# A change to a kernel

A Trainium2 kernel in raw Bass. Each change is traced through the code before it is run; then its result is given, and at the end why.

## The inputs

From the reference program:

~~~python
kernel_name = 'mk_flamingo_gated_d1_seqx_r4_434a43'
~~~

The reference program's inputs, by name, type and shape:

~~~text
x: float32 [2, 1024, 256]
ctx_1024: float32 [2, 64, 256]
mask_1x1xSxS2_fk1: float32 [1, 1, 1024, 64]
g_xattn: float32 [1]
g_ffn: float32 [1]
L0_xattn_Wq: float32 [256, 256]
L0_xattn_bq: float32 [256]
L0_xattn_Wk: float32 [256, 256]
L0_xattn_bk: float32 [256]
L0_xattn_Wv: float32 [256, 256]
L0_xattn_bv: float32 [256]
L0_xattn_Wo: float32 [256, 256]
L0_xattn_bo: float32 [256]
L0_ffn_W_fc: float32 [1024, 256]
L0_ffn_b_fc: float32 [1024]
L0_ffn_A_fc: float32 [16, 256]
L0_ffn_B_fc: float32 [1024, 16]
L0_ffn_W_proj: float32 [256, 1024]
L0_ffn_b_proj: float32 [256]
L0_ffn_A_proj: float32 [16, 1024]
L0_ffn_B_proj: float32 [256, 16]
~~~

## The kernel

This version passes the check below. Parts that the changes do not touch are left out, as marked.

~~~python
from contextlib import ExitStack
import concourse.bass as bass
from concourse import mybir
F32 = mybir.dt.float32
F32R = mybir.dt.float32r
BF16 = mybir.dt.bfloat16
ALU = mybir.AluOpType
ACT = mybir.ActivationFunctionType
AX_X = mybir.AxisListType.X
ABSMAX = bass.bass_isa.ReduceOp.absmax
P = 128
NEG = -1000000000.0
EPS = 1e-5
QMAX = 127.0
ROUNDER = 1.5 * 2.0**23
LORA_SCALING = 2.0
HIDDEN_SLOTS = 4
SHIFT_SLOTS = 4
LAG = 3
HIDDEN_TAIL = 4
EARLY = 2
EXP_AND_LN = "natural_log_exp_and_others"
def before_loop():
    return ([("biasT", 0), ("ctxT", 1), ("kT", 2), ("v", 3)]
            + [(("xT", k), 4 + k) for k in range(2)] + [(("q", m), m) for m in range(2)])
def weight_products():
    names = ("wfcT0", "wfcT1", "bfcT0", "bfcT1", "wprojT0", "wprojT1", "aT", "bprojT")
    return [(name, 6 + n % 2) for n, name in enumerate(names)]
def round_products(first, last):
    order = []
    if not first:
        order.append(("t2", 3))
    for u in range(8):
        order.append((("scores", u), u % 2))
        if u >= LAG:
            order.append((("shiftT", u - LAG), 2 + (u - LAG) % 2))
    order += [(("o", 0), 4), (("den", 0), 5)]
    order += [(("shiftT", u), 2 + u % 2) for u in range(8 - LAG, 8)]
    order += [(("o", 1), 4), (("den", 1), 5)]
    order += weight_products() if first else [(("down", t), 6 + t % 2) for t in range(4)]
    if not last:
        order += [(("xT", k), k) for k in range(2)]
    order += [(("proj", t), (4, 5, 2, 3)[t]) for t in range(4)]
    if not last:
        order += [(("q", m), m) for m in range(2)]
    order += [(("x2T", k), 4 + k) for k in range(2)] + [("lora1", 2)]
    order += [(("up", f), (6, 7, 0, 1, 4, 5, 6, 7)[f]) for f in range(8)]
    return order
def after_loop():
    return [("t2", 3)] + [(("down", t), (6, 7, 4, 5)[t]) for t in range(4)]
def flamingo_block(nc, x, ctx, mask, g_xattn, g_ffn, Wq, bq, Wk, bk, Wv, bv, Wo, bo,
                   W_fc, b_fc, A_fc, B_fc, W_proj, b_proj, A_proj, B_proj, out):
    NB, S, D = x.shape
    KC = ctx.shape[1]
    DH = 16
    H = D // DH
    F = W_fc.shape[0]
    R = A_fc.shape[0]
    KD = D // P
    HH = H // KD
    PAIRS = HH // 2
    HP = P // 2
    QUADS = H // 4
    FC = F // P
    T = 4
    N = T * P
    C = S // N
    CHUNKS = NB * C
    UNITS = KD * T
    SCORE_SCALE = float(DH) ** -0.5
    assert D == 256 and KC == 64 and C == 2 and NB * KC == P and F == 1024 and UNITS == 8 and 4 * DH == HP
    parts, bases, at = {}, {}, [0] * 8
    for name, order, times in (("before", before_loop(), 1), ("first", round_products(True, False), 1),
                               ("body", round_products(False, False), CHUNKS - 2),
                               ("last", round_products(False, True), 1), ("after", after_loop(), 1)):
        uses, place = [0] * 8, {}
        for key, bank in order:
# ... lines 78 to 81 left out
    def bank_of(part, key):
        return parts[part][key][0]
    def prior_uses(part, key, i=0):
        bank, use = parts[part][key]
        base, per_round = bases[part]
        if part == "body":
            return (i - 1) * per_round[bank] + (base[bank] + use)
        return base[bank] + use
    def nth(chunk, per_chunk, k=0):
        return chunk * per_chunk + (k + 1)
    with ExitStack() as stack:
        def sb(name, shape, dt=F32):
            return stack.enter_context(nc.sbuf_tensor(name, shape, dt))
        def sem(name):
            return stack.enter_context(nc.semaphore(name))
# ... lines 97 to 104 left out
        BIASES = KD + QUADS + FC
# ... lines 106 to 108 left out
        gates, gates_tanh = sb("gates", [P, 2]), sb("gates_tanh", [P, 2])
# ... lines 110 to 119 left out
        wprojT = sb("wprojT", [P, FC, D], F32R)
        wmax, wmax_all = sb("wmax", [P, 2]), sb("wmax_all", [P, 2])
        wscale, wscale_inv, lora_gain = sb("wscale", [P, 2]), sb("wscale_inv", [P, 2]), sb("lora_gain", [P, 2])
        ffn_gain = sb("ffn_gain", [P, 1])
        COPIES = 4
        LR = COPIES * R
        LOW = slice(LR // 2, LR)
        afc_sb = sb("afc_sb", [R, D])
# ... lines 128 to 130 left out
        aproj_sb = sb("aproj_sb", [R, F])
        aprojT = sb("aprojT", [P, FC, COPIES // 2, 2, R], F32R)
        bproj_lora, bproj_parts = sb("bproj_lora", [P, KD, R]), sb("bproj_parts", [P, 2, KD, COPIES, R], F32R)
        bprojT = sb("bprojT", [LR, 2, D], F32R)
# ... lines 135 to 145 left out
        probsT = sb("probsT", [P, KD, PAIRS, N])
        den_ln = sb("den_ln", [P, N])
        wfc_room = wfc_sb[:].rearrange("p f d -> p (f d)").rearrange("p (k n) -> p k n", n=N)
        oT, den_guess, den_fix = wfc_room[:, 0:KD], wfc_room[:, KD], wfc_room[:, KD + 1]
        x2T_hi, x2T_lo = sb("x2T_hi", [P, KD, N], F32R), sb("x2T_lo", [P, KD, N], F32R)
        t1, t2 = sb("t1", [LR, N], F32R), sb("t2", [LR, N], F32R)
        hidden = sb("hidden", [P, HIDDEN_SLOTS, N])
        weight_ints = hidden[:].rearrange("p s n -> p (s n)").bitcast(BF16)
        wfc_int = weight_ints[:, 0:FC * D].rearrange("p (f d) -> p f d", d=D)
        wproj_int = weight_ints[:, FC * D:2 * FC * D].rearrange("p (k f) -> p k f", f=F)
        h_hi, h_lo = sb("h_hi", [P, FC, N], F32R), sb("h_lo", [P, FC, N], F32R)
        ps = stack.enter_context(nc.psum_tensor("ps", [P, 8, 512], F32))
        bank_full = [sem(f"bank_full{k}") for k in range(8)]
        bank_free = [sem(f"bank_free{k}") for k in range(8)]
        ctx_loaded, k_loaded, v_loaded = sem("ctx_loaded"), sem("k_loaded"), sem("v_loaded")
        q_loaded, wo_loaded = sem("q_loaded"), sem("wo_loaded")
# ... lines 162 to 171 left out
        lora_gain_ready, lora_prepared = sem("lora_gain_ready"), sem("lora_prepared")
# ... lines 173 to 184 left out
        def wait_full(engine, part, key, i=0):
            engine.wait_ge(bank_full[bank_of(part, key)], prior_uses(part, key, i) + 1)
        def wait_read(engine, part, key, i=0):
            engine.wait_ge(bank_free[bank_of(part, key)], prior_uses(part, key, i) + 1)
        def bank(part, key):
            return ps[:, bank_of(part, key)]
        def freed(part, key):
            return bank_free[bank_of(part, key)]
# ... lines 193 to 214 left out
            def store(j):
                part = "body" if j + 1 < CHUNKS - 1 else "last" if j + 1 < CHUNKS else "after"
                for t in range(T):
                    wait_read(sp, part, ("down", t), j + 1)
                    sp.dma_start(out_tiles[j * T + t], out_sb[:, t]).then_inc(stored, 16)
# ... lines 220 to 228 left out
        def _(pool):
            steps = [0]
            def step(instruction):
                steps[0] += 1
                instruction.then_inc(pool_step, 1)
                pool.wait_ge(pool_step, steps[0])
# ... lines 235 to 250 left out
            def inverse_deviation(j, n):
                pool.wait_ge(moments_ready[n], nth(j, 1))
                nc.gpsimd.tensor_tensor(var_eps[:, n], moments[:, n, :, 1],
                                        epsilon[:].broadcast_to([P, T]), ALU.add).then_inc(var_eps_ready[n], 1)
                pool.wait_ge(var_eps_ready[n], nth(j, 1))
                nc.gpsimd.tensor_tensor(rstd[:, n], var_eps[:, n],
                                        minus_half[:].broadcast_to([P, T]), ALU.pow).then_inc(rstd_ready[n], 1)
            def add_gated_bias(dst, src, bias, ready, tiles=range(T)):
                for t in tiles:
                    last = nc.gpsimd.tensor_tensor(dst[:, t], src[:, t], bias[:], ALU.add)
                    if t == T - 1:
                        last.then_inc(ready, 1)
            def keys_low(e):
                nc.gpsimd.tensor_tensor(k_lo[:, e], kT_lo[:, :, e].unsqueeze(2).broadcast_to([P, QUADS, 4, KC]),
                                        quad_rows[:].unsqueeze(1).unsqueeze(3).broadcast_to([P, QUADS, 4, KC]),
                                        ALU.mult).then_inc(k_lo_ready, 1)
            def largest_weight(n):
                pool.wait_ge(wmax_ready, n + 1)
                nc.gpsimd.partition_all_reduce(wmax_all[:, n:n + 1], wmax[:, n:n + 1], P, ABSMAX)\
                    .then_inc(wmax_reduced, 1)
            def round_weights(n):
                flat = (wfc_sb, wproj_sb)[n][:].rearrange("p a d -> p (a d)")
                pool.wait_ge(wscale_ready, n + 1)
                nc.gpsimd.tensor_scalar(flat, flat, wscale_inv[:, n:n + 1], ROUNDER, ALU.mult, ALU.add)\
                    .then_inc(weights_rounded, 1)
            def prepare_lora():
                pool.wait_ge(lora_loaded, 16 * 4)
                pool.wait_ge(lora_gain_ready, 2)
                for n, a in enumerate((afc_sb, aproj_sb)):
                    nc.gpsimd.tensor_scalar(a[:], a[:], lora_gain[0:R, n:n + 1], 0.0, ALU.mult, ALU.add)
                bproj_copies = bproj_lora[:].unsqueeze(2).broadcast_to([P, KD, COPIES, R])
                bfc_copies = bfc_lora[:].unsqueeze(2).broadcast_to([P, FC, COPIES // 2, R])
                nc.gpsimd.tensor_scalar(bproj_parts[:, 0], bproj_copies, 1.0, 0.0, ALU.mult, ALU.add)
                step(nc.gpsimd.tensor_scalar(bfc_parts[:, :, :, 0], bfc_copies, 1.0, 0.0, ALU.mult, ALU.add))
                nc.gpsimd.tensor_tensor(bproj_parts[:, 1], bproj_copies, bproj_parts[:, 0].bitcast(F32), ALU.subtract)
                nc.gpsimd.tensor_tensor(bfc_parts[:, :, :, 1], bfc_copies, bfc_parts[:, :, :, 0].bitcast(F32),
                                        ALU.subtract).then_inc(lora_prepared, 1)
            inverse_deviation(0, 0)
            pool.wait_ge(consts_ready, 1)
            pool.wait_ge(kT_split, 2)
            keys_low(0)
            largest_weight(0)
            round_weights(0)
            def take_round(part, i):
                def shift(u):
                    slot = u % SHIFT_SLOTS
                    pool.wait_ge(max_ready, nth(i, UNITS, u))
                    nc.gpsimd.tensor_tensor(shifted[:, slot], shifted[:, slot],
                                            row_max[:, slot].unsqueeze(2).broadcast_to([P, HH, KC]), ALU.subtract)\
                        .then_inc(shifted_ready, 1)
                for u in range(UNITS):
                    shift(u)
                    if part == "first":
                        if u == 0:
                            pool.wait_ge(biases_gated, 1)
                        if u < T:
                            add_gated_bias(x2, x_sb, bo_gated, x_bo_ready, (u,))
                        if u == T:
                            largest_weight(1)
                if part == "first":
                    prepare_lora()
                if part != "last":
                    inverse_deviation(i + 1, 0)
                if part == "first":
                    round_weights(1)
                inverse_deviation(i, 1)
                if part == "first":
                    keys_low(1)
                if part != "first":
                    pool.wait_ge(stored, i * (16 * T))
                add_gated_bias(out_sb, x2, bproj_gated, x2_b_ready)
                for f in range(FC):
                    key = ("up", f)
                    pool.wait_ge(hidden_ready, nth(i, FC, f))
                    pool.sem_inc(freed(part, key), 1)
                    nc.gpsimd.tensor_scalar(h_hi[:, f], hidden[:, f % HIDDEN_SLOTS], 1.0, 0.0,
                                            ALU.mult, ALU.add).then_inc(h_hi_ready, 1)
                if part != "last":
                    pool.wait_ge(normed_ready[1], nth(i, T, T - 1))
                    add_gated_bias(x2, x_sb, bo_gated, x_bo_ready)
            take_round("first", 0)
# ... lines 332 to 335 left out
        def _(act):
            for v, row in ((bq, 0), (b_fc, KD + QUADS)):
                rows = v.rearrange("(k p) -> k p", p=P)
                act.dma_start(bias_rows[row:row + rows.shape[0], :], rows).then_inc(bias_loaded, 16)
            for n in range(2):
                act.dma_start(bias_rows[KD:KD + QUADS, n * HP:(n + 1) * HP],
# ... lines 342 to 351 left out
            act.sem_inc(freed("before", "biasT"), 1)
            wait_full(act, "before", "kT")
            for g in range(QUADS):
                last = nc.scalar.activation(kT[:, g], bank("before", "kT")[:, g * P:(g + 1) * P]
# ... lines 356 to 358 left out
            def normed_transposed(part, i):
                for k in range(KD):
                    key = ("xT", k)
                    wait_full(act, part, key, i)
                    nc.scalar.activation(xnT[:, k], bank(part, key), ACT.Copy).then_inc(freed(part, key), 1)
            def queries_high(part, i):
                for g in range(QUADS):
                    m, row = g // 2, g % 2 * HP
                    key = ("q", m)
                    if g % 2 == 0:
                        wait_full(act, part, key, i)
                    nc.scalar.activation(qT[0:HP, g], bank(part, key)[row:row + HP], ACT.Identity,
                                         bias=bq_cols[row:row + HP, m:m + 1]).then_inc(qhi_ready, 1)
            normed_transposed("before", 0)
            for n in range(2):
                for k in range(KD):
                    last = nc.scalar.activation(ctxT_twice[:, k, :, n], ctx_columns[:, k], ACT.Copy)
            last.then_inc(ctxT_twice_ready, 1)
            act.wait_ge(ctxT_twice_ready, 1)
            act.sem_inc(freed("before", "ctxT"), 1)
            queries_high("before", 0)
            act.wait_ge(gates_loaded, 32)
            nc.scalar.activation(gates_tanh[:], gates[:], ACT.Tanh).then_inc(gates_ready, 1)
            def t2_high(part, i):
                wait_full(act, part, "t2", i)
                nc.scalar.activation(t2[:], bank(part, "t2")[0:LR], ACT.Copy).then_inc(t2hi_ready, 1)
            def take_round(part, i):
                def exponentials(u):
                    m, t = u // T, u % T
                    key = ("shiftT", u)
                    wait_full(act, part, key, i)
                    nc.scalar.activation(probsT[:, m, :, t * P:(t + 1) * P],
                                         bank(part, key).rearrange("p (j n) -> p j n", j=PAIRS), ACT.Exp)\
                        .then_inc(freed(part, key), 1)
                def guess_inverse(m):
                    key = ("den", m)
                    wait_full(act, part, key, i)
                    nc.scalar.activation(den_ln[:], bank(part, key), ACT.Ln).then_inc(den_ln_ready, 1)
                    act.wait_ge(den_ln_ready, nth(i, KD, m))
                    if m == 1:
                        act.wait_ge(oT_ready, nth(i, KD, 0))
                    nc.scalar.activation(den_guess, den_ln[:], ACT.Exp, scale=-1.0).then_inc(den_guessed, 1)
                def unround_weights(n):
                    act.wait_ge(weights_clipped, n + 1)
                    nc.scalar.activation((wfc_int, wproj_int)[n], (wfc_sb, wproj_sb)[n][:], ACT.Copy, bias=-ROUNDER)\
                        .then_inc(wint_ready, 1)
# ... lines 405 to 407 left out
                for u in range(UNITS - LAG):
# ... lines 409 to 411 left out
                    if part == "first" and u == 2:
                        for n in range(2):
                            key = f"wfcT{n}"
                            wait_full(act, part, key)
                            nc.scalar.activation(wfcT[:, n], bank(part, key).bitcast(BF16), ACT.Copy)\
                                .then_inc(freed(part, key), 1)
                guess_inverse(0)
                for u in range(UNITS - LAG, UNITS):
                    exponentials(u)
                guess_inverse(1)
                if part == "first":
                    for n in range(2):
                        key = f"bfcT{n}"
                        wait_full(act, part, key)
                        nc.scalar.activation(bfcT[:, n * 512:(n + 1) * 512], bank(part, key)[0:LR], ACT.Copy)\
                            .then_inc(freed(part, key), 1)
                if part != "last":
                    normed_transposed(part, i)
                    if part == "first":
                        unround_weights(1)
                    queries_high(part, i)
                if part == "first":
                    for n in range(2):
                        key = f"wprojT{n}"
                        wait_full(act, part, key)
                        nc.scalar.activation(wprojT[:, n * FC // 2:(n + 1) * FC // 2],
                                             bank(part, key).bitcast(BF16).rearrange("p (f d) -> p f d", d=D),
                                             ACT.Copy).then_inc(freed(part, key), 1)
                    key = "bprojT"
                    wait_full(act, part, key)
                    nc.scalar.activation(bprojT[:], bank(part, key)[0:LR].rearrange("p (n d) -> p n d", n=2),
                                         ACT.Copy).then_inc(freed(part, key), 1)
                for k in range(KD):
                    key = ("x2T", k)
                    wait_full(act, part, key, i)
                    nc.scalar.activation(x2T_hi[:, k], bank(part, key), ACT.Copy).then_inc(x2hi_ready, 1)
                act.preload_act_table(ACT.Gelu)
                wait_full(act, part, "lora1", i)
                nc.scalar.activation(t1[:], bank(part, "lora1")[0:LR], ACT.Copy).then_inc(t1hi_ready, 1)
                for f in range(FC):
                    key = ("up", f)
                    wait_full(act, part, key, i)
                    act.wait_ge(h_split, nth(i, FC, f))
                    nc.scalar.activation(hidden[:, f % HIDDEN_SLOTS], bank(part, key), ACT.Gelu,
                                         bias=bfc_cols[:, f:f + 1], scale=wscale[:, 0:1]).then_inc(hidden_ready, 1)
            take_round("first", 0)
            with act.Fori(1, CHUNKS - 1) as i:
                take_round("body", i)
            take_round("last", CHUNKS - 1)
            t2_high("after", 0)
        @block.vector
        def _(dve):
            steps = [0]
            def step(instruction):
                steps[0] += 1
                instruction.then_inc(vector_step, 1)
                dve.wait_ge(vector_step, steps[0])
            def layernorm_stats(n, src, t):
                instruction = nc.vector.bn_stats(stats[:, n, t], src[:, t])
                if t == T - 1:
                    instruction.then_inc(stats_ready[n], 1)
            def layernorm_moments(n, j):
                dve.wait_ge(stats_ready[n], nth(j, 1))
                dve.sem_inc(stats_waited, 1)
                for t in range(T):
                    last = nc.vector.bn_aggr(moments[:, n, t], stats[:, n, t])
                last.then_inc(moments_ready[n], 1)
            def layernorm_apply(n, src, j):
                dve.wait_ge(moments_ready[n], nth(j, 1))
                dve.wait_ge(rstd_ready[n], nth(j, 1))
                for t in range(T):
                    nc.vector.tensor_scalar(normed[:, n, t], src[:, t], moments[:, n, t, 0:1], rstd[:, n, t:t + 1],
                                            ALU.subtract, ALU.mult).then_inc(normed_ready[n], 1)
            def queries_low(part, i, j, quads=range(QUADS)):
                for g in quads:
                    m, row = g // 2, g % 2 * HP
                    key = ("q", m)
                    dve.wait_ge(qhi_ready, nth(j, QUADS, g))
                    nc.vector.scalar_tensor_tensor(qT[HP:P, g], bank(part, key)[row:row + HP],
                                                   bq_cols[row:row + HP, m:m + 1], qT[0:HP, g].bitcast(F32),
                                                   ALU.add, ALU.subtract).then_inc(qT_ready, 1)
                    if g % 2:
                        dve.wait_ge(qT_ready, nth(j, QUADS, g))
                        dve.sem_inc(freed(part, key), 1)
# ... lines 496 to 509 left out
            dve.sem_inc(freed("before", "kT"), 1)
            dve.wait_ge(consts_ready, 1)
            def keys_high(e):
                nc.vector.tensor_tensor(k_hi[:, e],
                                        kT_hi[:, :, e].bitcast(F32).unsqueeze(2).broadcast_to([P, QUADS, 4, KC]),
                                        quad_rows[:].unsqueeze(1).unsqueeze(3).broadcast_to([P, QUADS, 4, KC]),
                                        ALU.mult).then_inc(k_hi_ready, 1)
            def largest_weights(n):
                dve.wait_ge((wfc_loaded, wproj_loaded)[n], 16)
                nc.vector.tensor_reduce(wmax[:, n:n + 1], (wfc_sb, wproj_sb)[n][:].rearrange("p a d -> p (a d)"), AX_X,
                                        ALU.max, apply_absolute_value=True).then_inc(wmax_ready, 1)
            def weight_scale(n):
                dve.wait_ge(wmax_reduced, n + 1)
                step(nc.vector.tensor_scalar(wscale[:, n:n + 1], wmax_all[:, n:n + 1], 1.0 / QMAX, None, ALU.mult))
                nc.vector.reciprocal(wscale_inv[:, n:n + 1], wscale[:, n:n + 1]).then_inc(wscale_ready, 1)
                dve.wait_ge(wscale_ready, n + 1)
                nc.vector.tensor_scalar(lora_gain[:, n:n + 1], wscale_inv[:, n:n + 1], LORA_SCALING, None, ALU.mult)\
                    .then_inc(lora_gain_ready, 1)
            keys_high(0)
            largest_weights(0)
            dve.wait_ge(mask_loaded, 16)
            step(nc.vector.tensor_scalar(mask_neg[:], mask_neg[:], NEG, None, ALU.mult))
            queries_low("before", 0, 0)
            weight_scale(0)
            dve.wait_ge(rows_loaded, 16 * 3)
            dve.wait_ge(gates_ready, 1)
            nc.vector.tensor_scalar(bo_gated[:], bo_gated[:], gates_tanh[:, 0:1], None, ALU.mult)
            nc.vector.tensor_scalar(bproj_gated[:], bproj_gated[:], gates_tanh[:, 1:2], None, ALU.mult)\
                .then_inc(biases_gated, 1)
            def read_a(part):
                wait_full(dve, part, "aT")
                src = bank(part, "aT")[:, 0:KD * R].rearrange("p (k r) -> p k r", k=KD)\
                    .unsqueeze(2).broadcast_to([P, KD, COPIES, R])
                src_proj = bank(part, "aT")[:, KD * R:(KD + FC) * R].rearrange("p (f r) -> p f r", f=FC)\
                    .unsqueeze(2).broadcast_to([P, FC, COPIES // 2, R])
                nc.vector.tensor_copy(afcT_hi[:], src)
                step(nc.vector.tensor_copy(aprojT[:, :, :, 0], src_proj))
                nc.vector.tensor_tensor(afcT_lo[:], src, afcT_hi[:].bitcast(F32), ALU.subtract)
                nc.vector.tensor_tensor(aprojT[:, :, :, 1], src_proj, aprojT[:, :, :, 0].bitcast(F32), ALU.subtract)\
                    .then_inc(freed(part, "aT"), 1)
            def clip_weights(n):
                flat = (wfc_sb, wproj_sb)[n][:].rearrange("p a d -> p (a d)")
                dve.wait_ge(weights_rounded, n + 1)
                nc.vector.tensor_scalar(flat, flat, ROUNDER + QMAX, ROUNDER - QMAX - 1, ALU.min, ALU.max)\
                    .then_inc(weights_clipped, 1)
            def t2_low(part, j, i):
                dve.wait_ge(t2hi_ready, nth(j, 1))
                nc.vector.tensor_tensor(t2[LOW], bank(part, "t2")[LOW], t2[LOW].bitcast(F32), ALU.subtract)\
                    .then_inc(freed(part, "t2"), 1)
            def gated_ffn(part, j, t, i):
                key = ("down", t)
                dve.wait_ge(x2_b_ready, nth(j, 1))
                wait_full(dve, part, key, i)
                nc.vector.scalar_tensor_tensor(out_sb[:, t], bank(part, key)[:, 0:D], ffn_gain[:, 0:1],
                                               out_sb[:, t], ALU.mult, ALU.add).then_inc(freed(part, key), 1)
            def take_round(part, i):
                entry, chunk_of_entry = (i // C, i % C) if isinstance(i, int) else (dve.snap(i // C), dve.snap(i % C))
                def mask_scores(u):
                    slot = u % SHIFT_SLOTS
                    key = ("scores", u)
                    wait_full(dve, part, key, i)
                    if u >= SHIFT_SLOTS:
                        wait_full(dve, part, ("shiftT", u - SHIFT_SLOTS), i)
                    nc.vector.tensor_tensor(
                        shifted[:, slot], bank(part, key).rearrange("p (h k) -> p h k", h=HH),
                        mask_neg[:, chunk_of_entry * T + u % T].unsqueeze(1).broadcast_to([P, HH, KC]), ALU.add)\
                        .then_inc(freed(part, key), 1)
                def row_maxima(u):
                    slot = u % SHIFT_SLOTS
                    wait_read(dve, part, ("scores", u), i)
                    nc.vector.tensor_reduce(row_max[:, slot], shifted[:, slot], AX_X, ALU.max).then_inc(max_ready, 1)
                def normalise(m):
                    dve.wait_ge(den_guessed, nth(i, KD, m))
                    nc.vector.tensor_tensor(den_fix, bank(part, ("den", m)), den_guess, ALU.mult)\
                        .then_inc(freed(part, ("den", m)), 1)
                    wait_full(dve, part, ("o", m), i)
                    nc.vector.scalar_tensor_tensor(oT[:, m], bank(part, ("o", m)), -1.0, den_guess,
                                                   ALU.mult, ALU.mult).then_inc(freed(part, ("o", m)), 1)
                    wait_read(dve, part, ("den", m), i)
                    wait_read(dve, part, ("o", m), i)
                    nc.vector.scalar_tensor_tensor(oT[:, m], den_fix, 2.0, oT[:, m],
                                                   ALU.subtract, ALU.mult).then_inc(oT_ready, 1)
                def gated_attention():
                    dve.wait_ge(x_bo_ready, nth(i, 1))
                    for t in range(T):
                        key = ("proj", t)
                        wait_full(dve, part, key, i)
                        nc.vector.scalar_tensor_tensor(x2[:, t], bank(part, key)[:, 0:D], gates_tanh[:, 0:1],
                                                       x2[:, t], ALU.mult, ALU.add).then_inc(freed(part, key), 1)
                        if t:
                            wait_read(dve, part, ("proj", t - 1), i)
                            layernorm_stats(1, x2, t - 1)
                    wait_read(dve, part, ("proj", T - 1), i)
                    layernorm_stats(1, x2, T - 1)
                def split_normed_low():
                    for k in range(KD):
                        key = ("x2T", k)
                        dve.wait_ge(x2hi_ready, nth(i, KD, k))
                        nc.vector.tensor_tensor(x2T_lo[:, k], bank(part, key), x2T_hi[:, k].bitcast(F32),
                                                ALU.subtract).then_inc(freed(part, key), 1)
                def split_lora1():
                    key = "lora1"
                    dve.wait_ge(t1hi_ready, nth(i, 1))
                    nc.vector.tensor_tensor(t1[LOW], bank(part, key)[LOW], t1[LOW].bitcast(F32), ALU.subtract)\
                        .then_inc(freed(part, key), 1)
                def split_hidden_low():
                    for f in range(FC):
                        dve.wait_ge(h_hi_ready, nth(i, FC, f))
                        nc.vector.tensor_tensor(h_lo[:, f], hidden[:, f % HIDDEN_SLOTS],
                                                h_hi[:, f].bitcast(F32), ALU.subtract).then_inc(h_split, 1)
                mask_scores(0)
                for u in range(UNITS):
# ... lines 622 to 624 left out
                    if part == "first" and u == 2:
                        wait_full(dve, "before", "v")
                        step(nc.vector.tensor_tensor(
                            v_twice[:], bank("before", "v").rearrange("p (b d) -> p b d", b=NB),
                            bv_sb[:].unsqueeze(1).broadcast_to([P, NB, D]), ALU.add))
                        dve.sem_inc(freed("before", "v"), 1)
                    if u == 2:
                        v_pairs = v_twice[:, entry, :].rearrange("p (j i d) -> p j i d", i=2, d=DH)
                        nc.vector.tensor_copy(v_blocks[0:KC, :, 0], v_pairs[0:KC, :, 0])
                        nc.vector.tensor_copy(v_blocks[KC:P, :, 1], v_pairs[KC:P, :, 1]).then_inc(v_blocks_ready, 1)
                    if part == "first":
                        if u == 0:
                            clip_weights(0)
                        if u == 3:
                            largest_weights(1)
                        if u == 5:
                            weight_scale(1)
                            nc.vector.tensor_scalar(ffn_gain[:], wscale[:, 1:2], gates_tanh[:, 1:2], None, ALU.mult)
                    else:
                        if u == 1:
                            t2_low(part, i - 1, i)
                        if u == 5:
                            gated_ffn(part, i - 1, 0, i)
                normalise(0)
                if part != "last":
                    dve.wait_ge(x_loaded, 16 * i + 32)
                    for t in range(T):
                        layernorm_stats(0, x_sb, t)
                    layernorm_moments(0, i + 1)
                if part != "first":
                    gated_ffn(part, i - 1, 1, i)
                if part != "last":
                    layernorm_apply(0, x_sb, i + 1)
                normalise(1)
                if part == "first":
                    clip_weights(1)
                else:
                    gated_ffn(part, i - 1, 2, i)
                if part == "body":
                    gated_ffn(part, i - 1, 3, i)
                gated_attention()
                layernorm_moments(1, i)
                if part == "last":
                    gated_ffn(part, i - 1, 3, i)
                if part != "last":
                    queries_low(part, i, i + 1, (0,))
                layernorm_apply(1, x2, i)
                if part == "first":
                    keys_high(1)
                    read_a(part)
                if part != "last":
                    queries_low(part, i, i + 1, (1, 2, 3))
                split_normed_low()
                split_lora1()
                split_hidden_low()
# ... lines 680 to 687 left out
        def _(pe):
            def claim(part, key, i=0):
                prior = prior_uses(part, key, i)
                if not isinstance(prior, int) or prior > 0:
                    pe.wait_ge(bank_free[bank_of(part, key)], prior)
                return bank(part, key)
            def done(instruction, part, key):
                instruction.then_inc(bank_full[bank_of(part, key)], 1)
            def transpose_normed(part, i, name, n, j):
                dst = [claim(part, (name, k), i) for k in range(KD)]
                for t in range(T):
                    pe.wait_ge(normed_ready[n], nth(j, T, t))
                    for k in range(KD):
                        last = nc.tensor.transpose(dst[k][:, t * P:(t + 1) * P],
                                                   normed[:, n, t, k * P:(k + 1) * P], ident[:])
                        if t == T - 1:
                            done(last, part, (name, k))
            def queries(part, i):
                for k in range(KD):
                    wait_read(pe, part, ("xT", k), i)
                for m in range(KD):
                    dst = claim(part, ("q", m), i)
                    for k in range(KD):
                        last = nc.tensor.matmul(dst, wq_sb[:, k, m * P:(m + 1) * P], xnT[:, k],
                                                start=(k == 0), stop=(k == KD - 1))
                    done(last, part, ("q", m))
# ... lines 714 to 731 left out
            done(nc.tensor.transpose(claim("before", "biasT")[:, 0:BIASES], bias_rows[:], ident[0:BIASES, 0:BIASES]),
                 "before", "biasT")
# ... lines 734 to 739 left out
            def values():
                pe.wait_ge(v_loaded, 16)
                pe.wait_ge(ctxT_twice_ready, 1)
                dst = claim("before", "v")
                for e in range(NB):
                    for k in range(KD):
                        last = nc.tensor.matmul(dst[:, e * D:(e + 1) * D],
                                                ctxT_twice[:, k, e].rearrange("p a n -> p (a n)"), wv_sb[:, k],
                                                start=(k == 0), stop=(k == KD - 1))
                done(last, "before", "v")
            def transpose_wfc(part):
                pe.wait_ge(wint_ready, 1)
                for k in range(KD):
                    dst = claim(part, f"wfcT{k}").bitcast(BF16)
                    for f in range(FC):
                        last = nc.tensor.transpose(dst[:, f * P:(f + 1) * P], wfc_int[:, f, k * P:(k + 1) * P],
                                                   ident_bf[:])
                    done(last, part, f"wfcT{k}")
            def transpose_bfc(part):
                pe.wait_ge(lora_prepared, 1)
                for n in range(2):
                    dst = claim(part, f"bfcT{n}")
                    for c in range(4):
                        last = nc.tensor.transpose(dst[0:LR, c * P:(c + 1) * P],
                                                   bfc_parts[:, n * 4 + c].rearrange("p g a r -> p (g a r)").bitcast(F32),
                                                   ident[:])
                    done(last, part, f"bfcT{n}")
            def transpose_wproj(part):
                pe.wait_ge(wint_ready, 2)
                for n in range(2):
                    dst = claim(part, f"wprojT{n}").bitcast(BF16)
                    for c in range(FC // 2):
                        f = n * FC // 2 + c
                        for k in range(KD):
                            last = nc.tensor.transpose(dst[:, c * D + k * P:c * D + (k + 1) * P],
                                                       wproj_int[:, k, f * P:(f + 1) * P], ident_bf[:])
                    done(last, part, f"wprojT{n}")
            def transpose_a_and_bproj(part):
                dst = claim(part, "aT")
                for n, (a, blocks) in enumerate(((afc_sb, KD), (aproj_sb, FC))):
                    for f in range(blocks):
                        column = (n * KD + f) * R
                        last = nc.tensor.transpose(dst[:, column:column + R], a[:, f * P:(f + 1) * P], ident[0:R, 0:R])
                done(last, part, "aT")
                dst = claim(part, "bprojT")
                for n in range(2):
                    for k in range(KD):
                        last = nc.tensor.transpose(dst[0:LR, n * D + k * P:n * D + (k + 1) * P],
                                                   bproj_parts[:, n, k].rearrange("p a r -> p (a r)").bitcast(F32),
                                                   ident[:])
                done(last, part, "bprojT")
            def lora2(part, j, f):
                pe.wait_ge(h_split, nth(j, FC, f + HIDDEN_SLOTS))
                for n, h in enumerate((h_hi, h_lo)):
                    last = nc.tensor.matmul(bank(part, "t2")[0:LR], aprojT[:, f].rearrange("p c a r -> p (c a r)"),
                                            h[:, f], start=(f == 0 and n == 0), stop=(f == FC - 1 and n == 1))
                if f == FC - 1:
                    done(last, part, "t2")
            def down(part, t, i, blocks=range(FC)):
                dst = claim(part, ("down", t), i) if blocks[0] == 0 else bank(part, ("down", t))
                tile = slice(t * P, (t + 1) * P)
                for f in blocks:
                    for n, h in enumerate((h_hi, h_lo)):
                        nc.tensor.matmul(dst[:, 0:D], h[:, f, tile], wprojT[:, f],
                                         start=(f == 0 and n == 0), stop=False)
                if blocks[-1] < FC - 1:
                    return
                wait_read(pe, part, "t2", i)
                for n in range(2):
                    last = nc.tensor.matmul(dst[:, 0:D], t2[:, tile], bprojT[:, n], start=False, stop=(n == 1))
                done(last, part, ("down", t))
            def take_round(part, i):
                entry = i // C if isinstance(i, int) else pe.snap(i // C)
                def scores(u):
                    m, t = u // T, u % T
                    if t == 0:
                        pe.wait_ge(qT_ready, nth(i, QUADS, 2 * m + 1))
                    dst = claim(part, ("scores", u), i)
                    for g in (2 * m, 2 * m + 1):
                        for n, keys in enumerate((k_hi, k_lo)):
                            last = nc.tensor.matmul(dst[:, g % 2 * 256:g % 2 * 256 + 256],
                                                    qT[:, g, t * P:(t + 1) * P],
                                                    keys[:, entry, g].rearrange("p h k -> p (h k)"),
                                                    start=(n == 0), stop=(n == 1))
                    done(last, part, ("scores", u))
                def transpose_shifted(u):
                    pe.wait_ge(shifted_ready, nth(i, UNITS, u))
                    dst = claim(part, ("shiftT", u), i)
                    for j in range(PAIRS):
                        last = nc.tensor.transpose(dst[:, j * P:(j + 1) * P],
                                                   shifted[:, u % SHIFT_SLOTS, 2 * j:2 * j + 2]
                                                   .rearrange("p h k -> p (h k)"), ident[:])
                    done(last, part, ("shiftT", u))
# ... lines 833 to 845 left out
                def project():
                    pe.wait_ge(oT_ready, nth(i, KD, 1))
                    for t in range(T):
                        dst = claim(part, ("proj", t), i)
                        for m in range(KD):
                            last = nc.tensor.matmul(dst[:, 0:D], oT[:, m, t * P:(t + 1) * P], wo_sb[:, m],
                                                    start=(m == 0), stop=(m == KD - 1))
                        done(last, part, ("proj", t))
# ... lines 854 to 866 left out
                def up_high(f):
                    dst = claim(part, ("up", f), i)
                    for k in range(KD):
                        pe.wait_ge(x2hi_ready, nth(i, KD, k))
                        nc.tensor.matmul(dst, wfcT[:, k, f * P:(f + 1) * P], x2T_hi[:, k], start=(k == 0), stop=False)
                def up_low(f):
                    for k in range(KD):
                        nc.tensor.matmul(bank(part, ("up", f)), wfcT[:, k, f * P:(f + 1) * P], x2T_lo[:, k],
                                         start=False, stop=False)
                def up_lora(f):
                    wait_read(pe, part, "lora1", i)
                    done(nc.tensor.matmul(bank(part, ("up", f)), bfcT[:, f * P:(f + 1) * P], t1[:],
                                          start=False, stop=True), part, ("up", f))
# ... lines 880 to 912 left out
                project()
                if part != "last":
                    queries(part, i)
                else:
                    down(part, 3, i)
                if part == "first":
                    transpose_wproj(part)
                    transpose_a_and_bproj(part)
                    pe.wait_ge(k_hi_ready, NB)
                    pe.wait_ge(k_lo_ready, NB)
                transpose_normed(part, i, "x2T", 1, i)
                for f in range(EARLY):
                    up_high(f)
# ... lines 926 to 930 left out
                    up_low(f)
                    up_lora(f - EARLY)
                    if f == HIDDEN_TAIL:
                        claim(next_part, "t2", i + 1)
                    if f >= HIDDEN_TAIL:
                        lora2(next_part, i, f - HIDDEN_TAIL)
                for f in range(FC - EARLY, FC):
                    up_lora(f)
            take_round("first", 0)
            with pe.Fori(1, CHUNKS - 1) as i:
                take_round("body", i)
            take_round("last", CHUNKS - 1)
            j = CHUNKS - 1
            for f in range(FC - HIDDEN_TAIL, FC):
                lora2("after", j, f)
            for t in range(T):
                down("after", t, 0)
_INS = ["x", "ctx_1024", "mask_1x1xSxS2_fk1", "g_xattn", "g_ffn",
# ... lines 949 to 951 left out
def kernel(**inputs):
# ... lines 953 to 957 left out
    for name in _INS:
        a = np.ascontiguousarray(inputs[name])
        arrays[f"in_{name}"] = a
        args.append(nc.dram_tensor(f"in_{name}", a.shape, mybir.dt.from_np(a.dtype), kind="ExternalInput").ap())
    shape = arrays["in_x"].shape
    out = nc.dram_tensor("out_0", shape, F32, kind="ExternalOutput").ap()
# ... lines 964 to 967 left out
~~~

## The check

Each version is built for the chip and then run in the instruction-level simulator with its race detector on. The run must end, and the outputs must be finite and agree with the reference within bounds. A version can fail by a data race, a semaphore race, a deadlock, NaN or inf, wrong values, a read of memory that it has not written, or a refusal by the build. The simulator fills memory that was never written with NaN and refuses most reads of bytes that still belong to an earlier tile. The race detector takes semaphore waits and drains, with what follows from them, as order. Queue order serves between TensorE's matmuls and transposes, except in the row-tile case below; on another engine it does not order a compute instruction's write after an earlier compute instruction's read, whatever the distance. It also counts as data races, when nothing orders them, two engines on one PSUM bank and 32-partition quadrant, reads included; two matmuls from different row tiles of one tiling mode into one bank and quadrant; and two Pool instructions in which different Q7 cores both read or both write the same 16 partitions, the cores being counted from each operand's start partition. A wait on an engine's compute instruction covers its earlier compute instructions. Most reads of SBUF or PSUM bytes last written under another tensor's name are refused, padding included.

## Change 1, to the kernel above

~~~diff
--- before.py
+++ after.py
@@ -22,9 +22,9 @@
 EXP_AND_LN = "natural_log_exp_and_others"
 def before_loop():
     return ([("biasT", 0), ("ctxT", 1), ("kT", 2), ("v", 3)]
-            + [(("xT", k), 4 + k) for k in range(2)] + [(("q", m), m) for m in range(2)])
+            + [(("xT", k), 4 + k) for k in range(2)] + [(("q", m), 6 + m) for m in range(2)])
 def weight_products():
-    names = ("wfcT0", "wfcT1", "bfcT0", "bfcT1", "wprojT0", "wprojT1", "aT", "bprojT")
+    names = ("wfcT0", "wfcT1", "bfcT0", "bfcT1", "aT", "bprojT")
     return [(name, 6 + n % 2) for n, name in enumerate(names)]
 def round_products(first, last):
     order = []
@@ -45,6 +45,8 @@
         order += [(("q", m), m) for m in range(2)]
     order += [(("x2T", k), 4 + k) for k in range(2)] + [("lora1", 2)]
     order += [(("up", f), (6, 7, 0, 1, 4, 5, 6, 7)[f]) for f in range(8)]
+    if first:
+        order += [(f"wprojT{n}", n) for n in range(2)]
     return order
 def after_loop():
     return [("t2", 3)] + [(("down", t), (6, 7, 4, 5)[t]) for t in range(4)]
@@ -150,9 +152,9 @@
         x2T_hi, x2T_lo = sb("x2T_hi", [P, KD, N], F32R), sb("x2T_lo", [P, KD, N], F32R)
         t1, t2 = sb("t1", [LR, N], F32R), sb("t2", [LR, N], F32R)
         hidden = sb("hidden", [P, HIDDEN_SLOTS, N])
-        weight_ints = hidden[:].rearrange("p s n -> p (s n)").bitcast(BF16)
-        wfc_int = weight_ints[:, 0:FC * D].rearrange("p (f d) -> p f d", d=D)
-        wproj_int = weight_ints[:, FC * D:2 * FC * D].rearrange("p (k f) -> p k f", f=F)
+        wfc_int = hidden[:].rearrange("p s n -> p (s n)").bitcast(BF16)[:, 0:FC * D].rearrange("p (f d) -> p f d", d=D)
+        wproj_int = probsT[:, 1].rearrange("p j n -> p (j n)").bitcast(BF16)[:, 0:KD * F]\
+            .rearrange("p (k f) -> p k f", f=F)
         h_hi, h_lo = sb("h_hi", [P, FC, N], F32R), sb("h_lo", [P, FC, N], F32R)
         ps = stack.enter_context(nc.psum_tensor("ps", [P, 8, 512], F32))
         bank_full = [sem(f"bank_full{k}") for k in range(8)]
@@ -275,9 +277,8 @@
                     .then_inc(weights_rounded, 1)
             def prepare_lora():
                 pool.wait_ge(lora_loaded, 16 * 4)
-                pool.wait_ge(lora_gain_ready, 2)
-                for n, a in enumerate((afc_sb, aproj_sb)):
-                    nc.gpsimd.tensor_scalar(a[:], a[:], lora_gain[0:R, n:n + 1], 0.0, ALU.mult, ALU.add)
+                pool.wait_ge(lora_gain_ready, 1)
+                nc.gpsimd.tensor_scalar(afc_sb[:], afc_sb[:], lora_gain[0:R, 0:1], 0.0, ALU.mult, ALU.add)
                 bproj_copies = bproj_lora[:].unsqueeze(2).broadcast_to([P, KD, COPIES, R])
                 bfc_copies = bfc_lora[:].unsqueeze(2).broadcast_to([P, FC, COPIES // 2, R])
                 nc.gpsimd.tensor_scalar(bproj_parts[:, 0], bproj_copies, 1.0, 0.0, ALU.mult, ALU.add)
@@ -305,13 +306,15 @@
                             pool.wait_ge(biases_gated, 1)
                         if u < T:
                             add_gated_bias(x2, x_sb, bo_gated, x_bo_ready, (u,))
-                        if u == T:
-                            largest_weight(1)
                 if part == "first":
                     prepare_lora()
                 if part != "last":
                     inverse_deviation(i + 1, 0)
                 if part == "first":
+                    largest_weight(1)
+                    pool.wait_ge(lora_gain_ready, 2)
+                    nc.gpsimd.tensor_scalar(aproj_sb[:], aproj_sb[:], lora_gain[0:R, 1:2], 0.0, ALU.mult, ALU.add)\
+                        .then_inc(lora_prepared, 1)
                     round_weights(1)
                 inverse_deviation(i, 1)
                 if part == "first":
@@ -376,9 +379,9 @@
             last.then_inc(ctxT_twice_ready, 1)
             act.wait_ge(ctxT_twice_ready, 1)
             act.sem_inc(freed("before", "ctxT"), 1)
-            queries_high("before", 0)
             act.wait_ge(gates_loaded, 32)
             nc.scalar.activation(gates_tanh[:], gates[:], ACT.Tanh).then_inc(gates_ready, 1)
+            queries_high("before", 0)
             def t2_high(part, i):
                 wait_full(act, part, "t2", i)
                 nc.scalar.activation(t2[:], bank(part, "t2")[0:LR], ACT.Copy).then_inc(t2hi_ready, 1)
@@ -427,16 +430,8 @@
                             .then_inc(freed(part, key), 1)
                 if part != "last":
                     normed_transposed(part, i)
-                    if part == "first":
-                        unround_weights(1)
                     queries_high(part, i)
                 if part == "first":
-                    for n in range(2):
-                        key = f"wprojT{n}"
-                        wait_full(act, part, key)
-                        nc.scalar.activation(wprojT[:, n * FC // 2:(n + 1) * FC // 2],
-                                             bank(part, key).bitcast(BF16).rearrange("p (f d) -> p f d", d=D),
-                                             ACT.Copy).then_inc(freed(part, key), 1)
                     key = "bprojT"
                     wait_full(act, part, key)
                     nc.scalar.activation(bprojT[:], bank(part, key)[0:LR].rearrange("p (n d) -> p n d", n=2),
@@ -454,6 +449,16 @@
                     act.wait_ge(h_split, nth(i, FC, f))
                     nc.scalar.activation(hidden[:, f % HIDDEN_SLOTS], bank(part, key), ACT.Gelu,
                                          bias=bfc_cols[:, f:f + 1], scale=wscale[:, 0:1]).then_inc(hidden_ready, 1)
+                    if part == "first":
+                        if f == 0:
+                            unround_weights(1)
+                        if f in (5, 6):
+                            n = f - 5
+                            key = f"wprojT{n}"
+                            wait_full(act, part, key)
+                            nc.scalar.activation(wprojT[:, n * FC // 2:(n + 1) * FC // 2],
+                                                 bank(part, key).bitcast(BF16).rearrange("p (f d) -> p f d", d=D),
+                                                 ACT.Copy).then_inc(freed(part, key), 1)
             take_round("first", 0)
             with act.Fori(1, CHUNKS - 1) as i:
                 take_round("body", i)
@@ -529,13 +534,13 @@
             largest_weights(0)
             dve.wait_ge(mask_loaded, 16)
             step(nc.vector.tensor_scalar(mask_neg[:], mask_neg[:], NEG, None, ALU.mult))
-            queries_low("before", 0, 0)
-            weight_scale(0)
             dve.wait_ge(rows_loaded, 16 * 3)
             dve.wait_ge(gates_ready, 1)
             nc.vector.tensor_scalar(bo_gated[:], bo_gated[:], gates_tanh[:, 0:1], None, ALU.mult)
             nc.vector.tensor_scalar(bproj_gated[:], bproj_gated[:], gates_tanh[:, 1:2], None, ALU.mult)\
                 .then_inc(biases_gated, 1)
+            queries_low("before", 0, 0, (0, 1))
+            weight_scale(0)
             def read_a(part):
                 wait_full(dve, part, "aT")
                 src = bank(part, "aT")[:, 0:KD * R].rearrange("p (k r) -> p k r", k=KD)\
@@ -635,11 +640,8 @@
                     if part == "first":
                         if u == 0:
                             clip_weights(0)
-                        if u == 3:
-                            largest_weights(1)
-                        if u == 5:
-                            weight_scale(1)
-                            nc.vector.tensor_scalar(ffn_gain[:], wscale[:, 1:2], gates_tanh[:, 1:2], None, ALU.mult)
+                        if u == 1:
+                            queries_low("before", 0, 0, (2, 3))
                     else:
                         if u == 1:
                             t2_low(part, i - 1, i)
@@ -651,26 +653,31 @@
                     for t in range(T):
                         layernorm_stats(0, x_sb, t)
                     layernorm_moments(0, i + 1)
+                if part == "first":
+                    largest_weights(1)
                 if part != "first":
                     gated_ffn(part, i - 1, 1, i)
                 if part != "last":
                     layernorm_apply(0, x_sb, i + 1)
                 normalise(1)
                 if part == "first":
-                    clip_weights(1)
+                    weight_scale(1)
+                    nc.vector.tensor_scalar(ffn_gain[:], wscale[:, 1:2], gates_tanh[:, 1:2], None, ALU.mult)
+                    keys_high(1)
                 else:
                     gated_ffn(part, i - 1, 2, i)
                 if part == "body":
                     gated_ffn(part, i - 1, 3, i)
                 gated_attention()
                 layernorm_moments(1, i)
+                if part == "first":
+                    clip_weights(1)
                 if part == "last":
                     gated_ffn(part, i - 1, 3, i)
                 if part != "last":
                     queries_low(part, i, i + 1, (0,))
                 layernorm_apply(1, x2, i)
                 if part == "first":
-                    keys_high(1)
                     read_a(part)
                 if part != "last":
                     queries_low(part, i, i + 1, (1, 2, 3))
@@ -775,6 +782,7 @@
                                                        wproj_int[:, k, f * P:(f + 1) * P], ident_bf[:])
                     done(last, part, f"wprojT{n}")
             def transpose_a_and_bproj(part):
+                pe.wait_ge(lora_prepared, 2)
                 dst = claim(part, "aT")
                 for n, (a, blocks) in enumerate(((afc_sb, KD), (aproj_sb, FC))):
                     for f in range(blocks):
@@ -916,7 +924,6 @@
                 else:
                     down(part, 3, i)
                 if part == "first":
-                    transpose_wproj(part)
                     transpose_a_and_bproj(part)
                     pe.wait_ge(k_hi_ready, NB)
                     pe.wait_ge(k_lo_ready, NB)
@@ -934,8 +941,12 @@
                         claim(next_part, "t2", i + 1)
                     if f >= HIDDEN_TAIL:
                         lora2(next_part, i, f - HIDDEN_TAIL)
+                    if part == "first" and f == 4:
+                        transpose_wproj(part)
                 for f in range(FC - EARLY, FC):
                     up_lora(f)
+                if part == "first":
+                    wait_read(pe, part, "wprojT1")
             take_round("first", 0)
             with pe.Fori(1, CHUNKS - 1) as i:
                 take_round("body", i)
~~~

### Trace

1. The diff in order, no judgement.
 - `before_loop`: `("q", m)` moves from banks 0/1 to 6/7.
 - `weight_products`: the `wprojT` pair leaves; `aT` and `bprojT` stay on 6/7.
 - `round_products`: with `first`, `wprojT0`, `wprojT1` are appended after the `up` entries, on banks 0 and 1.
 - `wproj_int` moves from `hidden` to a BF16 view of `probsT[:, 1]`.
 - `prepare_lora`: waits `lora_gain_ready` 1, scales only `afc_sb`.
 - Pool `take_round`: `largest_weight(1)` moves after `inverse_deviation(i + 1, 0)`; a wait for 2, the `aproj_sb` scaling and a second `lora_prepared` increment follow.
 - ACT: Tanh moves before `queries_high`; `unround_weights(1)` moves to after Gelu `f == 0`, the `wprojT` copies to after Gelu 5 and 6.
 - DVE: gated biases move earlier; `queries_low` is split (0,1)/(2,3); `largest_weights(1)`, `weight_scale(1)`, `ffn_gain`, `keys_high(1)`, `clip_weights(1)` move.
 - PE: `lora_prepared` 2 before `aT`; `transpose_wproj` moves into the `up` loop at `f == 4`; a final `wait_read` on `wprojT1`.

2. Do `q` on 6/7 and the split `queries_low` block the start? `wfcT0` needs bank 6 free once, given by quads 0 and 1 before the round. `wfcT1` needs bank 7 free once, given by quads 2 and 3 at DVE `u == 1`. Scores 0 to 3 need `qT_ready` 2; scores 4 needs 4. ACT gives all four `qhi_ready` before its round without needing DVE's round. Scores 0 and 1 now need only `biasT` and `ctxT` freed, both by ACT `sem_inc`. Tanh precedes `queries_high` and needs only the gate loads, so `gates_ready` arrives. No cycle.

3. Is the new `wproj_int` in bounds and ordered? `probsT[:, 1]` is 4 × 512 fp32 = 8192 bytes; the view takes 2 × 1024 × 2 = 4096 bytes, under the same tensor name. ACT writes it after `wait_full` on `up` 0, a later PE instruction than the value and denominator products of `m = 1`, whose `den` ACT has waited for besides. PE reads it after `wint_ready` 2. The next exponentials into it run on ACT after `wait_full` on `wprojT1`, which covers PE's reads. The hidden slots 0 and 1 still hold `wfc_int`, consumed when ACT waited for both `wfcT` products. Ordered.

4. Can the moved Pool and DVE scale chain cycle? DVE: `layernorm_moments(0, 1)`, `largest_weights(1)`, `layernorm_apply(0, ...)`, `normalise(1)`, `weight_scale(1)`. Pool: `prepare_lora` (needs gain 1, from `weight_scale(0)`), `inverse_deviation(1, 0)`, `largest_weight(1)` (needs `wmax_ready` 2), then gain 2, then `round_weights(1)`. Each wait points to something earlier on the other queue. `clip_weights(1)` needs `weights_rounded` 2, which Pool issues before it waits for `moments_ready[1]`. `ffn_gain` reads `wscale` behind `step`'s wait and `gates_tanh` behind `gates_ready`. `lora_prepared` goes to 1 then 2 on one queue with waits in between, so each threshold has one meaning. This closes.

5. Does `transpose_a_and_bproj` cycle? It waits for `lora_prepared` 2, behind `weight_scale(1)`, which DVE reaches before `gated_attention`. `up` 0 on bank 6 needs `aT` freed by `read_a`, which DVE reaches after `clip_weights(1)`. `bprojT` is freed by the ACT copy before the x2T copies. Nothing here needs a later PE instruction.

6. Can `transpose_wproj` claim its banks at `f == 4`? The claim is `pe.wait_ge(bank_free[...], prior)`, with priors counted from the order lists. Lines 926-930, with the loop head, are left out. The printed body has `up_low(f)`, `up_lora(f - EARLY)`, and the tail `for f in range(FC - EARLY, FC): up_lora(f)` covers 6 and 7, so the loop covers `up_lora` 0 to 5 at `f` = 2 to 7. By hand:
 - `f == 2`: `up_lora(0)`.
 - `f == 3`: `up_lora(1)`.
 - `f == 4`: `up_lora(2)`, claim of `t2`, `lora2(..., 0)`, then `transpose_wproj`.
 - `f == 5`: `up_lora(3)`.

7. Bank 0, for `wprojT0`: earlier uses are `biasT`, scores 0, 2, 4, 6, `xT` 0, `q` 0 and `up` 2, eight in all. `up` 2 is made full by `up_lora(2)` in the same trip; ACT runs Gelu 2 and Pool's `pool.sem_inc(freed(part, key), 1)` raises the bank's semaphore to 8. `lora2(..., 0)` waits for `h_split` 5; Gelu 0 to 3 are let through by thresholds 1 to 4, which implies four counts raised in advance (that line is not printed), so 5 is the first split of `hidden`. `wint_ready` 2 comes after Gelu 0. This half proceeds.

8. Bank 1, for `wprojT1`: earlier uses are `ctxT`, scores 1, 3, 5, 7, `xT` 1, `q` 1 and `up` 3, since the `up` tuple gives `(6, 7, 0, 1, ...)[3] = 1`. The prior is 1 + 4 + 1 + 1 + 1 = 8. Frees available without `up` 3 number 7. The eighth is Pool's `sem_inc` after `hidden_ready` 4, which needs Gelu 3, which does `wait_full` on `("up", 3)`. That full signal comes only from `done` in `up_lora(3)`, issued at `f == 5`. PE's queue stands at the claim in `f == 4`, so it never issues `up_lora(3)`. Could another increment stand in? The first round's `q` 1 is already counted, and the pre-loop `q` 1 now frees bank 7. No spare count exists.

9. Who else stops? ACT stands at `wait_full` for `up` 3, Pool at `hidden_ready` 4, DVE at `h_hi_ready` 4, PE at `bank_free[1]` 8. That is a closed cycle, independent of timing.

10. The removed PE call in its old place took its `wint_ready` wait along, kept inside the function; the added final `wait_read` on `wprojT1` is never reached. The `keys_high(1)` move reads `kT_hi` and `quad_rows`, already used by `keys_high(0)`, and only raises `k_hi_ready` sooner.

11. Weighing: steps 2 to 5 close. Step 8 gives a cycle in the first round on every schedule, before any output. The hidden loop head is the only unseen part, and the printed `up_lora` indices fix what it must cover. The forecast is a deadlock, with PE waiting for bank 1 to be freed from `up` 3.

Verdict before the run: it deadlocks (chance of passing: 4 in 100).

### Result

The version deadlocked.

~~~text
DeadlockException: Deadlock detected!
simulate(): machine quiescent with 26 timeline(s) still parked — deadlock:
  core 0 I-1635: parked on SemWait { wait: SyncWait { sync_type: semaphore, id: 109, ant_name: Some("bank_free1"), wait_mode: sem_ge_imm, wait_value: Some(8), wait_reg: None }, receive_overhead_ns: 29 }
  core 0 I-194: parked on SemWait { wait: SyncWait { sync_type: semaphore, id: 175, ant_name: Some("hidden_ready"), wait_mode: sem_ge_imm, wait_value: Some(4), wait_reg: None }, receive_overhead_ns: 8 }
  core 0 I-459: parked on SemWait { wait: SyncWait { sync_type: semaphore, id: 101, ant_name: Some("bank_full1"), wait_mode: sem_ge_imm, wait_value: Some(8), wait_reg: None }, receive_overhead_ns: 4 }
  core 0 I-73: parked on SemWait { wait: SyncWait { sync_type: semaphore, id: 171, ant_name: Some("x_bo_ready"), wait_mode: sem_ge_imm, wait_value: Some(2), wait_reg: None }, receive_overhead_ns: 0 }
[cut]
~~~

## Trying a fix

Step 8 found it: PE is parked on `bank_free1` 8 in the `wprojT1` claim, ACT on `bank_full1` 8 for `("up", 3)`, Pool on `hidden_ready` 4. The repair issues `up_lora(3)` first: the transposes move to `f == 5`.

~~~diff
--- before.py
+++ after.py
@@ -942,5 +942,5 @@
                     if f >= HIDDEN_TAIL:
                         lora2(next_part, i, f - HIDDEN_TAIL)
-                    if part == "first" and f == 4:
+                    if part == "first" and f == 5:
                         transpose_wproj(part)
                 for f in range(FC - EARLY, FC):
~~~

At `f == 5`, `up_lora(3)` precedes the claim, so Gelu 3 and Pool's increment bring bank 1 to 8. ACT's copies follow Gelu 5 and 6; `lora2` needs only Gelu 1 to 3 there, so no new wait closes a cycle. Use counts and space stay the same. The remaining risk is a race that the deadlock hid, in the moved scale chain or the `probsT` view; the traced waits cover both. Chance of passing: 86 in 100.

The patched version passed the check.

The run confirms that, with the call at `f == 5`, the first round's claims are met and no hidden race shows; the patched version was not run on a chip. The patch cures the fault without additional waits. PE now issues `up_lora(3)` before the transposes, but `up_lora(4)` still queues behind them. A call at `f == 6` would also follow `up_lora(3)`. The forecast's "`lora2` needs only Gelu 1 to 3" names the wrong steps. At `f == 5` the call is `lora2(..., 1)`, which waits for `h_split` 6. With four counts raised in advance, that is the splits of `hidden` 0 and 1, so it needs Gelu 0 and 1. The advance count itself rests on a left-out line.

## Why change 1 failed

A claim by use count is safe only if the instructions that lead to each counted free do not stand behind it on its own queue. The count comes from `order += [(f"wprojT{n}", n) for n in range(2)]`, which lists the pair after every `up` entry. Before the change the pair used banks 6 and 7 and was claimed ahead of the `up` loop. The cycle lies in semaphore counts and queue order, so a chip would hang likewise (not run).

The trace in hindsight. Steps 6 to 9 decided it, and the run of change 1 bears them out. Step 11 contains false words: it calls the loop head "the only unseen part", although step 7 had also relied on a line that is not printed. Step 6 rested on the left-out loop head, inferred from the printed `up_lora` tail, and step 7 on an unprinted advance count of `h_split`; the parked values agree with both. The patched version, which keeps the other moves, settles steps 2 to 5 for the simulator.

To carry over. When work that claims a PSUM bank is moved into a software-pipelined TensorE loop, count the bank's earlier uses and check that the instruction completing the last of them is issued before the claim on the same queue, and that the bank can then be freed without any instruction behind the claim.
